# A change to a kernel

A Trainium2 kernel in raw Bass. Each change is traced through the code before it is run; then its result is given, and at the end why.

## The inputs

From the reference program:

~~~python
kernel_name = 'mk_sandwich_d1_jaxref_r8_140a74'
~~~

The reference program's inputs, by name, type and shape:

~~~text
L0_attn_x: float32 [2, 1024, 128]
L0_attn_wq: float32 [128, 1024]
L0_attn_wk_down: float32 [128, 64]
L0_attn_wv_down: float32 [128, 64]
L0_attn_wk_up: float32 [32, 128]
L0_attn_wv_up: float32 [32, 128]
L0_attn_wo: float32 [1024, 128]
L0_ffn_gate_weight: float32 [32, 128]
L0_ffn_gate_bias: float32 [32]
L0_ffn_w_gate: float32 [32, 128, 64]
L0_ffn_w_up: float32 [32, 128, 64]
L0_ffn_w_down: float32 [32, 64, 128]
L0_ffn_shared_w_gate: float32 [128, 64]
L0_ffn_shared_w_up: float32 [128, 64]
L0_ffn_shared_w_down: float32 [64, 128]
L0_ffn_anchor_w_gate: float32 [16, 128, 32]
L0_ffn_anchor_w_up: float32 [16, 128, 32]
L0_ffn_anchor_w_down: float32 [16, 32, 128]
~~~

## The kernel

This version passes the check below. Parts that the changes do not touch are left out, as marked.

~~~python
from contextlib import ExitStack
import concourse.bass as bass
from concourse import mybir
ACT = mybir.ActivationFunctionType
ALU = mybir.AluOpType
AX = mybir.AxisListType
F32 = mybir.dt.float32
F32R = mybir.dt.float32r
BF16 = mybir.dt.bfloat16
U32 = mybir.dt.uint32
P = 128
B, T, D = 2, 1024, 128
HEADS, GROUPS, HD, LAT = 8, 2, 128, 32
REP = HEADS // GROUPS
CH = 512
TPC = CH // P
CPB = T // CH
NCH = B * CPB
NT = B * T // P
SCALE = HD ** -0.5
EPS = 1e-5
QROWS = 3 * LAT
KROWS = QROWS + 3
MASK = -1e30
E, EI = 32, 64
L, LI = 16, 32
SI = 64
EG, ETOP, GTOP = 4, 6, 2
EPG = E // EG
ET, LT = E * EI // P, L * LI // P
MT = ET + LT + 1
WROWS = 3 * E + L
ROUTED_SCALE, ANCHOR_ALPHA = 0.2, 0.1
BIG = 3.0e38
SENTINEL = 3.2e38
CHUNKS = [(b, c if b == 0 else CPB - 1 - c) for b in range(B) for c in range(CPB)]
CHUNK = [CPB * b + c for b, c in CHUNKS]
BLOCKS = [(b, c, g) for b, c in CHUNKS for g in range(GROUPS)]
NB = len(BLOCKS)
SBANKS = 6
KTBUF = 3
EXP_LAG = 0
TAIL = 4
PV_LAG = 3
PV_STEP = 2
YL_LAG = 1
QRING = 3
MISC_KINDS = ("xT", "kproj", "vproj", "proj", "shift", "rb", "post_out", "post_T", "post_logits", "post_cwT", "fin_T")
ROUTE_STEPS = 9
PACE = 2
QUIET = ("load", "scale", "wsplit", "post_add", "fin_add")
TAKES = {"xn_mom": {"ln"}, "post_out": {"ln", "misc", "post"}, "fin_T": {"ln", "misc"}}
GIVES = {"xT": {"ln"}, "post_nrm": {"misc"}, "post_T": {"ln"}, "post_cwT": {"post"}, "fin_nrm": {"misc"}, "fin_add": {"ln"}}
def make_timeline():
    line = []
    slots = 0
    held = set()
    agenda = []
    def put(ev):
        line.append(ev)
        held.update(TAKES.get(ev[0], ()))
        held.difference_update(GIVES.get(ev[0], ()))
    def chain(*steps):
        agenda.append([slots + steps[0][0], list(steps)])
    def may(ev):
        needs = set(TAKES.get(ev[0], ()))
        if ev[0] in MISC_KINDS:
            needs.add("misc")
        return not needs & held
    def tick(limit=1, tensor=True):
        for c in list(agenda):
            while c[1] and c[0] <= slots and may(c[1][0][1]):
                ev = c[1][0][1]
                loud = ev[0] not in QUIET
                if loud and (limit == 0 or (ev[0] in MISC_KINDS and not tensor)):
                    break
                limit -= loud
                put(ev)
                c[1].pop(0)
                if c[1]:
                    c[0] = slots + c[1][0][0]
            if not c[1]:
                agenda.remove(c)
    def until(ev):
        nonlocal slots
        while ev not in line:
            slots += 1
            tick(2)
    def product():
        ev = pvs.pop(0)[1]
        n, kt, h = ev[1:]
        if n >= 1 and (kt, h) == (0, 0):
            until(("yl", n - 1))
        put(ev)
        if (kt, h) == (block_kts(n) - 1, 1):
            until(("rb", n))
            steps = [(YL_LAG, ("yl", n))]
            if BLOCKS[n][2] == GROUPS - 1:
                steps += post(n // GROUPS)
            agenda.insert(0, [slots + steps[0][0], steps])
    def slot(ev):
        nonlocal slots
        pair = ev if ev[0] == "pair" else None
        if pair:
            n = pair[1][1]
            until(("proj", n))
            for c in range(BLOCKS[n][1] + 1):
                until(("kproj", BLOCKS[n][0] * CPB + c))
            for step in pair[1:]:
                put(step)
        else:
            until(("shift", ev[1]))
            put(ev)
        slots += 1
        if pair:
            exps.append([slots + EXP_LAG, pair])
            if pair == p1(n)[-1]:
                scale = [(1, ("scale", n))] if BLOCKS[n][1] else []
                agenda.insert(0, [slots + EXP_LAG, [(0, ("split", n)), (1, ("shift", n)), *scale, (1, ("rs", n)), (2, ("rb", n))]])
        while exps and exps[0][0] <= slots:
            for step in exps.pop(0)[1][1:]:
                put(("exp", *step[1:]))
        if ev[0] == "p2" and ev[3] == 1:
            pvs.extend([slots + PV_LAG + PV_STEP * h, ("pv", ev[1], ev[2], h)] for h in range(2))
        due = bool(pvs) and pvs[0][0] <= slots
        if due:
            product()
        tick(1, not due)
    def post(m):
        return ([(1, ("post_out", m)), (2, ("post_mom", m)), (2, ("post_nrm", m)), (0, ("post_add", m)), (PACE, ("post_mom2", m)),
                 (PACE, ("post_nrm2", m)), (PACE, ("post_T", m)), (PACE, ("post_logits", m))]
                + [(PACE, ("route", m, r)) for r in range(ROUTE_STEPS)] + [(PACE, ("post_cwT", m))])
    def tokens(c):
        return [(1, ("xn_mom", c)), (2, ("xn_nrm", c)), (2, ("xT", c)), (2, ("kproj", c)), (2, ("vproj", c))]
    pvs = []
    exps = []
    def p1(n):
        c = BLOCKS[n][1]
        steps = [("p1", n, i, j, h) for i in range(TPC) for j in range(REP) for h in range(c + 1)]
        return [("pair", *steps[k:k + 2]) for k in range(0, len(steps), 2)]
    for ev in [("xn_mom", 0), ("xn_nrm", 0), ("xT", 0), ("setup_T",), ("kproj", 0), ("setup_am",), ("proj", 0), ("vproj", 0), ("load", 0)]:
        put(ev)
    chain((2, ("proj", 1)))
    chain(*tokens(1))
    chain(*tokens(2), *tokens(3))
    p1s = [ev for n in range(NB) for ev in p1(n)]
    p2s = [[("p2", n, kt, p) for kt in range(block_kts(n)) for p in range(2)] for n in range(NB)]
    done = 0
    def lead(upto):
        nonlocal done
        while done < upto:
            slot(p1s[done])
            done += 1
    lead(len(p1(0)))
    at, mark, goal = 0, 0, len(p1(0))
    for n in range(NB):
        if n in (2, 4):
            which = n // 2 - 1
            chain(*[(2, ("wsplit", which, t)) for t in range(0, MT, 3)], *([(0, ("load", 1))] if which == 0 else []))
        for x, ev in enumerate(p2s[n]):
            left = len(p2s[n]) - x
            if x == 0 and n == 0:
                agenda.insert(0, [slots, [(0, ("proj", 2))]])
            if left == TAIL // 2 and n + 3 < NB:
                agenda.insert(0, [slots, [(0, ("proj", n + 3))]])
            if left == TAIL and n >= 0:
                mark, goal = at, goal + (len(p1(n + 1)) if n + 1 < NB else 0)
            slot(ev)
            at += 1
            step = n if left > TAIL else n + 1
            more = len(p1(step + 1)) if step + 1 < NB else 0
            span = len(p2s[0]) - TAIL if step == 0 else len(p2s[min(step, NB - 1)])
            lead(goal + -(-more * (at - mark) // span))
    while pvs:
        slots += 1
        product()
    while any(c[1][0][1][0] == "yl" for c in agenda):
        slots += 1
        tick()
    for k in range(NCH * MT + 2):
        if k < NCH * MT:
            until(("post_cwT", k // MT))
            put(("gu", k // MT, k % MT))
        if k >= 2:
            m, t = divmod(k - 2, MT)
            put(("down", m, t))
            if t == MT - 1:
                put(("fin_copy", m))
                chain((2, ("fin_T", m)), (3, ("fin_mom", m)), (2, ("fin_nrm", m)), (0, ("fin_add", m)))
        slots += 2
        tick()
    while agenda:
        slots += 1
        tick()
    return line
def block_kts(n):
    return TPC * (BLOCKS[n][1] + 1)
TIMELINE = make_timeline()
SLOT = {ev: u for u, ev in enumerate(e for e in TIMELINE if e[0] in ("p1", "p2"))}
EXP = {("p1" if ev[0] == "exp" else "p2", *ev[1:]): k for k, ev in enumerate(e for e in TIMELINE if e[0] in ("exp", "p2"))}
P1_LAST = {ev[1]: ev for ev in SLOT if ev[0] == "p1"}
def place_scores():
    bank, before, users, at = {}, {}, [0] * SBANKS, 0
    for ev in SLOT:
        width = 2 if ev[0] == "p2" else 1
        assert at % width == 0
        bank[ev] = at
        before[ev] = max(users[at:at + width])
        users[at:at + width] = [EXP[ev] + 1] * width
        at = (at + width) % SBANKS
    return bank, before
BANK, EXPS_BEFORE = place_scores()
MISC = {ev: k for k, ev in enumerate(e for e in TIMELINE if e[0] in MISC_KINDS)}
P1 = {ev: k for k, ev in enumerate(e for e in TIMELINE if e[0] == "p1")}
PV = {ev: k for k, ev in enumerate(e for e in TIMELINE if e[0] == "pv")}
LN = {ev: k for k, ev in enumerate(e for e in TIMELINE if e[0] in ("xn_mom", "post_mom", "post_mom2", "fin_mom"))}
WSPLITS = range(0, MT, 3)
def build(nc, x, wq, wk_down, wv_down, wk_up, wv_up, wo, gate_weight, gate_bias, w_gate, w_up, w_down,
          shared_w_gate, shared_w_up, shared_w_down, anchor_w_gate, anchor_w_up, anchor_w_down, out):
    with ExitStack() as ctx:
        def sb(name, shape, dt=F32):
            return ctx.enter_context(nc.sbuf_tensor(name, shape, dt))
        def sem(name):
            return ctx.enter_context(nc.semaphore(name))
        x_sb = sb("x_sb", [P, NT, D])
        xT_hi = sb("xT_hi", [P, NT * P], F32R)
        xT_lo = sb("xT_lo", [P, NT * P], F32R)
        kst = sb("kst", [P, GROUPS, B * T], F32R)
        qst = sb("qst", [P, QRING, REP, CH], F32R)
        v_sb = sb("v_sb", [P, NT, GROUPS * LAT])
        q_hi = sb("q_hi", [P, CH], F32R)
        q_lo = sb("q_lo", [P, CH], F32R)
        k_hi = sb("k_hi", [GROUPS * LAT, CH], F32R)
        k_lo = sb("k_lo", [GROUPS * LAT, CH], F32R)
        probs = sb("probs", [P, KTBUF, REP, CH])
        ylat = sb("ylat", [P, GROUPS, CH])
        raw = sb("raw", [P, 3 * HEADS * HD])
        w_hi = sb("w_hi", [P, 2, MT, P], F32R)
        w_lo = sb("w_lo", [P, 2, MT, P], F32R)
        wd = sb("wd", [P, MT, D])
        wkv = sb("wkv", [P, P])
        wkv_hi = sb("wkv_hi", [P, P], F32R)
        wkv_lo = sb("wkv_lo", [P, P], F32R)
        small = sb("small", [E, 3, P])
        smallT = sb("smallT", [P, 3 * E])
        a_s = sb("a_s", [P, HEADS * LAT])
        a_hi = sb("a_hi", [P, HEADS * LAT], F32R)
        a_lo = sb("a_lo", [P, HEADS * LAT], F32R)
        m_sb = sb("m_sb", [P, GROUPS, D])
        gwT_hi = sb("gwT_hi", [P, E], F32R)
        gwT_lo = sb("gwT_lo", [P, E], F32R)
        bias = sb("bias", [P, E])
        ident = sb("ident", [P, P])
        ident_bf = sb("ident_bf", [P, P], BF16)
        mask1 = sb("mask1", [P, P], BF16)
        mask2 = sb("mask2", [P, P], BF16)
        sel = sb("sel", [WROWS, MT - 1, P], BF16)
        anchor_lo = sb("anchor_lo", [P, L])
        lower = sb("lower", [P, EG, EG])
        half = sb("half", [P, 1])
        nmax_h = sb("nmax_h", [P, 2, TPC, REP, CPB])
        sums_h = sb("sums_h", [P, 2, TPC, REP, CPB])
        nmax = sb("nmax", [P, TPC, REP])
        scales = sb("scales", [P, TPC, REP, CPB])
        scaled = sb("scaled", [P, TPC, REP, CPB])
        sums = sb("sums", [P, TPC, REP])
        rsum = sb("rsum", [P, TPC, REP])
        rsum_w = sb("rsum_w", [P, TPC, REP, LAT])
        nm_rest = sb("nm_rest", [P, 2, TPC, REP])
        nm3 = sb("nm3", [P, TPC, 3, REP], BF16)
        shift_rows = sb("shift_rows", [3 * REP, 2, CH], F32R)
        rb = sb("rb", [P, 2, CH])
        stats = sb("stats", [P, TPC, 6])
        mv = sb("mv", [P, TPC, 2])
        var_eps = sb("var_eps", [P, TPC])
        rstd = sb("rstd", [P, TPC])
        normed = sb("normed", [P, TPC, D])
        enx = sb("enx", [P, TPC, E])
        score = sb("score", [P, TPC, E])
        biased = sb("biased", [P, TPC, E])
        top_g = sb("top_g", [P, TPC, EG, 8])
        gscore = sb("gscore", [P, TPC, EG])
        above = sb("above", [P, TPC, EG, EG])
        ties = sb("ties", [P, TPC, EG, EG])
        rank = sb("rank", [P, TPC, EG])
        gtake = sb("gtake", [P, TPC, EG])
        gout = sb("gout", [P, TPC, EG])
        cand = sb("cand", [P, TPC, E + 2])
        cand_rep = sb("cand_rep", [P, TPC, E + 2])
        top8 = sb("top8", [P, TPC, 8])
        top_at = sb("top_at", [P, TPC, 8], U32)
        best = sb("best", [P, TPC])
        wsum = sb("wsum", [P, TPC])
        cw = sb("cw", [P, 2, TPC, E])
        dist = sb("dist", [P, 2, TPC, L])
        weights = sb("weights", [P, TPC, WROWS], BF16)
        cwT = sb("cwT", [WROWS, NCH, CH], BF16)
        moe = probs[:].rearrange("p a j n -> p (a j) n")
        oT = moe[:, 6, :]
        y_out = ylat[:].rearrange("p r (t d) -> p r t d", d=D)
        wq_sb = raw[:, 0:HEADS * HD]
        wo_sb = raw[:, HEADS * HD:2 * HEADS * HD].rearrange("p (h d) -> p h d", d=D)
        wqT = raw[:, 2 * HEADS * HD:3 * HEADS * HD].rearrange("p (h d) -> p h d", d=D)
        w_raw = raw[:, 0:MT * P].rearrange("p (t c) -> p t c", c=P)
        ps = ctx.enter_context(nc.psum_tensor("ps", [P, 6, CH], F32))
        acc = ctx.enter_context(nc.psum_tensor("acc", [P, CH], F32))
        misc = ctx.enter_context(nc.psum_tensor("misc", [P, CH], F32))
        misc_bf = misc[:].bitcast(BF16)
        def keys_of(ev):
            _, n, i, j, h = ev
            return CH if h < BLOCKS[n][1] else P * (i + 1)
        x_in = [sem(f"x_in{c}") for c in range(NCH)]
        kv_w_in = sem("kv_w_in")
        up_w_in = sem("up_w_in")
        attn_w_in = sem("attn_w_in")
        bias_in = sem("bias_in")
        gu_w_in = sem("gu_w_in")
        down_w_in = sem("down_w_in")
        consts = sem("consts")
        var_ready = sem("var_ready")
        rstd_ready = sem("rstd_ready")
        normed_ready = sem("normed_ready")
        wT_full = sem("wT_full")
        wqT_ready = sem("wqT_ready")
        small_ready = sem("small_ready")
        am_full = sem("am_full")
        setup_done = sem("setup_done")
        wkv_ready = sem("wkv_ready")
        resid_ready = sem("resid_ready")
        misc_full = sem("misc_full")
        misc_free = sem("misc_free")
        hi_ready = sem("hi_ready")
        lo_ready = sem("lo_ready")
        k_in = [sem(f"k_in{c}") for c in range(NCH)]
        q_in = [sem(f"q_in{r}") for r in range(QRING)]
        shift_in = [sem(f"shift_in{r}") for r in range(QRING)]
        slot_full = sem("slot_full")
        slot_free = sem("slot_free")
        nmax_ready = sem("nmax_ready")
        scales_due = sem("scales_due")
        scales_ready = sem("scales_ready")
        nm3_ready = sem("nm3_ready")
        rsum_ready = sem("rsum_ready")
        shift_ready = sem("shift_ready")
        pv_done = sem("pv_done")
        ylat_ready = sem("ylat_ready")
        logits_read = sem("logits_read")
        weights_ready = sem("weights_ready")
        cwT_ready = sem("cwT_ready")
        split_done = sem("split_done")
        anchors_scaled = sem("anchors_scaled")
        gu_full = sem("gu_full")
        silu_ready = sem("silu_ready")
        h_ready = sem("h_ready")
        down_done = sem("down_done")
        oT_ready = sem("oT_ready")
        y_ready = sem("y_ready")
        y_stored = [sem(f"y_stored{r}") for r in range(2)]
        vec_link = sem("vec_link")
        pool_link = sem("pool_link")
        HILO = {ev: k for k, ev in enumerate(e for e in TIMELINE if e[0] in ("xT", "kproj", "proj", "post_T"))}
        x_rows = x.rearrange("b t d -> (b t) d").rearrange("(n p) d -> p n d", p=P)
        out_rows = out.rearrange("b t d -> (b t) d").rearrange("(n p) d -> p n d", p=P)
        block = ctx.enter_context(nc.Block())
        @block.sync
        def _(sp):
            def load_inner(experts, anchors, shared):
                sp.dma_start(w_raw[:, 0:ET, :].rearrange("p t (e i) -> p (t e) i", i=EI), experts.rearrange("e d i -> d e i")).then_inc(gu_w_in, 16)
                sp.dma_start(w_raw[:, ET:ET + LT, :].rearrange("p t (e i) -> p (t e) i", i=LI), anchors.rearrange("e d i -> d e i")).then_inc(gu_w_in, 16)
                for r in range(2):
                    sp.dma_start(w_raw[:, MT - 1, SI * r:SI * r + SI], shared).then_inc(gu_w_in, 16)
            for c in range(NCH):
                if c == 1:
                    sp.dma_start(wkv[:, 0:GROUPS * LAT], wk_down).then_inc(kv_w_in, 16)
                    sp.dma_start(wkv[:, GROUPS * LAT:], wv_down).then_inc(kv_w_in, 16)
                    sp.dma_start(small[:, 0, :], wk_up).then_inc(up_w_in, 16)
                    sp.dma_start(small[:, 1, :], wv_up).then_inc(up_w_in, 16)
                    sp.dma_start(small[:, 2, :], gate_weight).then_inc(up_w_in, 16)
                    sp.dma_start(wq_sb, wq).then_inc(attn_w_in, 16)
                    sp.dma_start(wo_sb, wo.rearrange("(h p) d -> p h d", p=P)).then_inc(attn_w_in, 16)
                sp.dma_start(x_sb[:, TPC * c:TPC * c + TPC, :], x_rows[:, TPC * c:TPC * c + TPC, :]).then_inc(x_in[c], 16)
            sp.dma_start(bias[:], gate_bias.partition_broadcast(P)).then_inc(bias_in, 16)
            sp.dma_start(wd[:, 0:ET, :], w_down.rearrange("e i d -> (e i) d").rearrange("(t p) d -> p t d", p=P)).then_inc(down_w_in, 16)
            sp.dma_start(wd[:, ET:ET + LT, :], anchor_w_down.rearrange("e i d -> (e i) d").rearrange("(t p) d -> p t d", p=P)).then_inc(down_w_in, 16)
            sp.dma_start(wd[0:SI, MT - 1, :], shared_w_down).then_inc(down_w_in, 16)
            for ev in TIMELINE:
                kind = ev[0]
                if ev == ("load", 0):
                    sp.wait_ge(setup_done, 1)
                    load_inner(w_gate, anchor_w_gate, shared_w_gate)
                elif ev == ("load", 1):
                    sp.wait_ge(split_done, len(WSPLITS))
                    load_inner(w_up, anchor_w_up, shared_w_up)
                elif kind == "kproj":
                    c = ev[1]
                    sp.wait_ge(lo_ready, HILO[ev] + 1)
                    for g in range(GROUPS):
                        rows = slice(LAT * g, LAT * g + LAT)
                        for r, part in enumerate((k_hi, k_lo, k_hi)):
                            sp.dma_start(kst[LAT * r:LAT * r + LAT, g, CH * c:CH * c + CH].bitcast(F32), part[rows, :].bitcast(F32)).then_inc(k_in[c], 16)
                elif kind == "proj":
                    n = ev[1]
                    sp.wait_ge(lo_ready, HILO[ev] + 1)
                    if n >= QRING:
                        last = n - QRING
                        sp.wait_ge(slot_full, SLOT["p2", last, block_kts(last) - 1, 1] + 1)
                    for r, part in enumerate((q_hi, q_hi, q_lo)):
                        for j in range(REP):
                            sp.dma_start(qst[LAT * r:LAT * r + LAT, n % QRING, j, :].bitcast(F32), part[LAT * j:LAT * j + LAT, :].bitcast(F32)).then_inc(q_in[n % QRING], 16)
                elif kind == "shift":
                    n = ev[1]
                    sp.wait_ge(shift_ready, n + 1)
                    for r in range(3):
                        sp.dma_start(qst[QROWS + r:QROWS + r + 1, n % QRING, :, :].bitcast(F32), shift_rows[REP * r:REP * r + REP, n % 2, :].bitcast(F32)).then_inc(shift_in[n % QRING], 16)
                elif kind == "fin_add":
                    m = ev[1]
                    sp.wait_ge(y_ready, m + 1)
                    sp.dma_start(out_rows[:, TPC * CHUNK[m]:TPC * CHUNK[m] + TPC, :], y_out[:, m % 2]).then_inc(y_stored[m % 2], 16)
            for r in range(2):
                sp.wait_ge(y_stored[r], 16 * (NCH // 2))
        @block.gpsimd
        def _(pool):
            links = [0]
            def link(ins):
                links[0] += 1
                ins.then_inc(pool_link, 1)
                pool.wait_ge(pool_link, links[0])
            link(nc.gpsimd.memset(ident[:], 0.0))
            nc.gpsimd.affine_select(out=ident[:], in_=ident[:], compare_op=ALU.not_equal, fill=1.0, base=0,
                                    pattern=[[-1, P]], channel_multiplier=1).then_inc(consts, 1)
            nc.gpsimd.memset(half[:], -0.5).then_inc(consts, 1)
            def rstd_of(ev):
                pool.wait_ge(var_ready, LN[ev] + 1)
                link(nc.gpsimd.tensor_scalar(var_eps[:], mv[:, :, 1], EPS, None, ALU.add))
                nc.gpsimd.tensor_tensor(rstd[:], var_eps[:], half[:].to_broadcast([P, TPC]), ALU.pow).then_inc(rstd_ready, 1)
            pool.wait_ge(consts, 2)
            rstd_of(("xn_mom", 0))
            link(nc.gpsimd.memset(ident_bf[:], 0.0))
            nc.gpsimd.affine_select(out=ident_bf[:], in_=ident_bf[:], compare_op=ALU.not_equal, fill=1.0, base=0,
                                    pattern=[[-1, P]], channel_multiplier=1).then_inc(consts, 1)
            link(nc.gpsimd.memset(mask1[:], 0.0))
            nc.gpsimd.affine_select(out=mask1[:], in_=mask1[:], compare_op=ALU.is_ge, fill=MASK, base=0,
                                    pattern=[[-1, P]], channel_multiplier=1).then_inc(consts, 1)
            link(nc.gpsimd.memset(mask2[:], 0.0))
            nc.gpsimd.affine_select(out=mask2[:], in_=mask2[:], compare_op=ALU.is_ge, fill=MASK, base=0,
                                    pattern=[[1, P]], channel_multiplier=-1).then_inc(consts, 1)
            pool.wait_ge(consts, 5)
            nc.gpsimd.memset(kst[QROWS:KROWS, :, :].bitcast(F32), 1.0).then_inc(consts, 1)
            pool.wait_ge(consts, 6)
            rstd_of(("xn_mom", 1))
            link(nc.gpsimd.memset(sel[:], 0.0))
            for part in range(3):
                v = sel[:, 0:ET, :].rearrange("p t (e i) -> p t e i", e=2)
                link(nc.gpsimd.affine_select(out=v, in_=v, compare_op=ALU.not_equal, fill=1.0, base=-E * part,
                                             pattern=[[-2, ET], [-1, 2], [0, EI]], channel_multiplier=1))
            v = sel[:, ET:ET + LT, :].rearrange("p t (e i) -> p t e i", e=P // LI)
            nc.gpsimd.affine_select(out=v, in_=v, compare_op=ALU.not_equal, fill=1.0, base=-3 * E,
                                    pattern=[[-(P // LI), LT], [-1, P // LI], [0, LI]], channel_multiplier=1).then_inc(consts, 1)
            nc.gpsimd.iota(anchor_lo[:], pattern=[[E // L, L]], base=0, channel_multiplier=0,
                           allow_small_or_imprecise_dtypes=True).then_inc(consts, 1)
            link(nc.gpsimd.memset(lower[:], 0.0))
            nc.gpsimd.affine_select(out=lower[:], in_=lower[:], compare_op=ALU.is_ge, fill=1.0, base=0,
                                    pattern=[[-1, EG], [1, EG]], channel_multiplier=0).then_inc(consts, 1)
            nc.gpsimd.memset(cand[:, :, E:E + 2], SENTINEL).then_inc(consts, 1)
            pool.wait_ge(down_w_in, 48)
            nc.gpsimd.tensor_scalar(wd[:, ET:ET + LT, :], wd[:, ET:ET + LT, :], ANCHOR_ALPHA, None, ALU.mult).then_inc(anchors_scaled, 1)
            for ev in TIMELINE:
                kind = ev[0]
                if ev in LN and ev not in (("xn_mom", 0), ("xn_mom", 1)):
                    rstd_of(ev)
                elif kind == "post_add":
                    m = ev[1]
                    rows = x_sb[:, TPC * CHUNK[m]:TPC * CHUNK[m] + TPC, :]
                    pool.wait_ge(normed_ready, NORMED["post_nrm", m] + 1)
                    nc.gpsimd.tensor_tensor(rows, rows, normed[:], ALU.add).then_inc(resid_ready, 1)
                elif kind == "fin_add":
                    m = ev[1]
                    pool.wait_ge(normed_ready, NORMED["fin_nrm", m] + 1)
                    if m >= 2:
                        pool.wait_ge(y_stored[m % 2], 16 * (m // 2))
                    nc.gpsimd.tensor_tensor(y_out[:, m % 2], x_sb[:, TPC * CHUNK[m]:TPC * CHUNK[m] + TPC, :], normed[:], ALU.add).then_inc(y_ready, 1)
                elif kind == "wsplit":
                    _, a, t = ev
                    if t == 0:
                        pool.wait_ge(gu_w_in, 16 * 4 * (a + 1))
                    ts = slice(t, min(MT, t + 3))
                    link(nc.gpsimd.tensor_copy(w_hi[:, a, ts, :], w_raw[:, ts, :]))
                    nc.gpsimd.tensor_tensor(w_lo[:, a, ts, :], w_raw[:, ts, :], w_hi[:, a, ts, :].bitcast(F32), ALU.subtract).then_inc(split_done, 1)
        CONSTS = 10
        @block.scalar
        def _(act):
            def evacuate_hi(ev, dst, src):
                act.wait_ge(misc_full, MISC[ev] + 1)
                nc.scalar.activation(dst, src, ACT.Copy).then_inc(hi_ready, 1)
            for ev in TIMELINE:
                kind = ev[0]
                if kind == "setup_T":
                    act.wait_ge(wT_full, 2)
                    nc.scalar.activation(wqT, ps[:, 0:2, :].rearrange("p a (h d) -> p (a h) d", d=D), ACT.Copy).then_inc(wqT_ready, 1)
                elif kind in ("xT", "post_T"):
                    c = ev[1] if kind == "xT" else CHUNK[ev[1]]
                    evacuate_hi(ev, xT_hi[:, CH * c:CH * c + CH], misc[:])
                elif kind == "kproj":
                    c = ev[1]
                    if c >= 1:
                        act.wait_ge(k_in[c - 1], 16 * 3 * GROUPS)
                    evacuate_hi(ev, k_hi[:], misc[0:GROUPS * LAT, :])
                elif kind == "proj":
                    n = ev[1]
                    if n >= 1:
                        act.wait_ge(q_in[(n - 1) % QRING], 16 * 3 * REP * ((n - 1) // QRING + 1))
                    evacuate_hi(ev, q_hi[:], misc[:])
                elif kind == "exp":
                    _, n, i, j, h = ev
                    p1 = ("p1", *ev[1:])
                    scores = ps[:, BANK[p1], 0:keys_of(p1)]
                    act.wait_ge(nmax_ready, P1[p1] + 1)
                    nc.scalar.activation(scores, scores, ACT.Exp, bias=nmax_h[:, n % 2, i, j, h:h + 1],
                                         accum_out=sums_h[:, n % 2, i, j, h:h + 1]).then_inc(slot_free, 1)
                elif kind == "scale":
                    act.wait_ge(scales_due, SCALED[ev] + 1)
                    nc.scalar.activation(scales[:], scales[:], ACT.Exp).then_inc(scales_ready, 1)
                elif kind == "p2":
                    _, n, kt, p = ev
                    u = SLOT[ev]
                    off = P * max(0, kt - TPC * BLOCKS[n][1])
                    k = PV["pv", n, kt, 0] // 2
                    act.wait_ge(slot_full, u + 1)
                    if k >= KTBUF:
                        act.wait_ge(pv_done, 2 * (k - KTBUF + 1))
                    nc.scalar.activation(probs[:, k % KTBUF, 2 * p:2 * p + 2, off:CH], ps[:, BANK[ev]:BANK[ev] + 2, 0:CH - off], ACT.Exp).then_inc(slot_free, 1)
                elif kind == "post_logits":
                    act.wait_ge(misc_full, MISC[ev] + 1)
                    nc.scalar.activation(enx[:].rearrange("p t e -> p (t e)"), misc[:, 0:TPC * E], ACT.Exp, scale=-1.0).then_inc(logits_read, 1)
                elif kind == "gu":
# ... lines 536 to 539 left out
                    if k == 0:
                        act.wait_ge(pv_done, len(PV))
                    nc.scalar.activation(moe[0:rows, k % 2, :], ps[0:rows, 3 * (k % 2), :], ACT.Silu).then_inc(silu_ready, 1)
                elif kind == "fin_copy":
                    m = ev[1]
# ... lines 545 to 549 left out
        def _(dve):
            links = [0]
            def link(ins):
                links[0] += 1
                ins.then_inc(vec_link, 1)
                dve.wait_ge(vec_link, links[0])
            def moments(src):
                for t in range(TPC):
                    last = nc.vector.bn_stats(stats[:, t, :], src[:, t, :])
                link(last)
                for t in range(TPC):
                    last = nc.vector.bn_aggr(mv[:, t, :], stats[:, t, :])
                last.then_inc(var_ready, 1)
# ... lines 563 to 579 left out
            def evacuate_lo(ev, dst, src, hi):
                dve.wait_ge(misc_full, MISC[ev] + 1)
                dve.wait_ge(hi_ready, HILO[ev] + 1)
                nc.vector.tensor_tensor(dst, src, hi.bitcast(F32), ALU.subtract).then_inc(lo_ready, 1)
            def halves(dst_hi, dst_lo, src):
                link(nc.vector.tensor_copy(dst_hi, src))
                return nc.vector.tensor_tensor(dst_lo, src, dst_hi.bitcast(F32), ALU.subtract)
            for ev in TIMELINE:
# ... lines 588 to 601 left out
                elif kind == "setup_am":
# ... lines 603 to 607 left out
                    dve.wait_ge(am_full, 2)
                    nc.vector.tensor_copy(m_sb[:].rearrange("p g d -> p (g d)"), ps[:, 4, 0:GROUPS * D]).then_inc(setup_done, 1)
                elif kind == "xT":
                    c = ev[1]
                    evacuate_lo(ev, xT_lo[:, CH * c:CH * c + CH], misc[:], xT_hi[:, CH * c:CH * c + CH])
                elif kind == "kproj":
                    c = ev[1]
                    evacuate_lo(ev, k_lo[:], misc[0:GROUPS * LAT, :], k_hi[:])
                elif kind == "proj":
                    n = ev[1]
                    evacuate_lo(ev, q_lo[:], misc[:], q_hi[:])
                elif kind == "vproj":
                    c = ev[1]
                    dve.wait_ge(misc_full, MISC[ev] + 1)
                    nc.vector.tensor_copy(v_sb[:, TPC * c:TPC * c + TPC, :].rearrange("p t l -> p (t l)"),
                                          misc[:, 0:TPC * GROUPS * LAT]).then_inc(misc_free, 1)
                elif kind == "p1":
                    _, n, i, j, h = ev
# ... lines 626 to 628 left out
                elif kind == "split":
# ... lines 630 to 632 left out
                    if BLOCKS[n][1]:
                        link(nc.vector.tensor_tensor(nmax[:], nmax_h[:, n % 2, :, :, 0], nmax_h[:, n % 2, :, :, 1], ALU.min))
                        left = nmax[:]
                        nc.vector.tensor_tensor(scales[:], nmax[:].unsqueeze(3).to_broadcast([P, TPC, REP, CPB]),
                                                nmax_h[:, n % 2], ALU.subtract).then_inc(scales_due, 1)
                    if n >= 1:
                        dve.wait_ge(misc_full, MISC["shift", n - 1] + 1)
                    for part in range(3):
                        ins = nc.vector.tensor_copy(nm3[:, :, part, :], left)
# ... lines 642 to 646 left out
                        left = nm_rest[:, part]
                elif kind == "shift":
                    n = ev[1]
                    dve.wait_ge(misc_full, MISC[ev] + 1)
                    if n >= 2:
                        dve.wait_ge(shift_in[(n - 2) % QRING], 48 * ((n - 2) // QRING + 1))
                    nc.vector.tensor_copy(shift_rows[:, n % 2, :], misc[0:3 * REP, :]).then_inc(shift_ready, 1)
                elif kind == "rs":
                    n = ev[1]
# ... lines 656 to 663 left out
                    if n >= 1:
                        dve.wait_ge(misc_full, MISC["rb", n - 1] + 1)
                    nc.vector.tensor_copy(rsum_w[:], rsum[:].unsqueeze(3).to_broadcast([P, TPC, REP, LAT])).then_inc(rsum_ready, 1)
                elif kind == "rb":
                    n = ev[1]
# ... lines 669 to 672 left out
                elif kind == "yl":
# ... lines 674 to 676 left out
                    dve.wait_ge(misc_free, FREED["rb", n] + 1)
                    if n >= GROUPS:
                        dve.wait_ge(misc_full, MISC["post_out", n // GROUPS - 1] + 1)
                    nc.vector.tensor_tensor(ylat[:, g, :], acc[:], rb[:, n % 2, :], ALU.mult).then_inc(ylat_ready, 1)
                elif kind == "post_mom":
                    m = ev[1]
                    dve.wait_ge(misc_full, MISC["post_out", m] + 1)
                    moments(misc[:].rearrange("p (t d) -> p t d", d=D))
                elif kind == "post_nrm":
# ... lines 686 to 766 left out
                elif kind == "gu":
# ... lines 768 to 774 left out
                    if t == MT - 1:
                        nc.vector.tensor_tensor(moe[0:rows, 4 + k % 2, :], moe[0:rows, k % 2, :], ps[0:rows, bank + 1, :], ALU.mult).then_inc(h_ready, 1)
                    else:
                        link(nc.vector.tensor_tensor(moe[:, 2 + k % 2, :], moe[:, k % 2, :], ps[:, bank + 1, :], ALU.mult))
                        nc.vector.tensor_tensor(moe[:, 4 + k % 2, :], moe[:, 2 + k % 2, :], ps[:, bank + 2, :], ALU.mult).then_inc(h_ready, 1)
                elif kind == "fin_mom":
                    m = ev[1]
# ... lines 782 to 787 left out
        def _(pe):
            def misc_turn(ev):
# ... lines 790 to 792 left out
                before = MISC_ORDER[k - 1]
                if before[0] in ("xT", "kproj", "proj", "post_T"):
                    pe.wait_ge(lo_ready, HILO[before] + 1)
                elif before[0] == "shift":
                    pe.wait_ge(shift_ready, before[1] + 1)
                elif before[0] == "post_logits":
                    pe.wait_ge(logits_read, before[1] + 1)
                elif before[0] == "post_cwT":
                    pe.wait_ge(cwT_ready, before[1] + 1)
                elif before[0] in ("post_out", "fin_T"):
                    pe.wait_ge(normed_ready, NORMED[before[0].replace("out", "nrm").replace("T", "nrm"), before[1]] + 1)
                else:
                    pe.wait_ge(misc_free, FREED[before] + 1)
            def three(dst, lhs, rhs):
                nc.tensor.matmul(dst, lhs[0], rhs[0], start=True, stop=False)
                nc.tensor.matmul(dst, lhs[0], rhs[1], start=False, stop=False)
                return nc.tensor.matmul(dst, lhs[1], rhs[0], start=False, stop=True)
            for ev in TIMELINE:
# ... lines 811 to 820 left out
                elif kind == "setup_am":
# ... lines 822 to 826 left out
                    for h in range(HEADS):
                        g, j = h // REP, h % REP
                        last = nc.tensor.matmul(ps[LAT * j:LAT * j + LAT, 4, D * g:D * g + D], smallT[:, E:E + LAT], wo_sb[:, h, :], start=True, stop=True)
                    last.then_inc(am_full, 1)
# ... lines 831 to 846 left out
                elif kind == "vproj":
                    c = ev[1]
                    misc_turn(ev)
                    wv = slice(GROUPS * LAT, 2 * GROUPS * LAT)
                    for t in range(TPC):
                        cols = slice(CH * c + P * t, CH * c + P * t + P)
                        last = three(misc[:, GROUPS * LAT * t:GROUPS * LAT * (t + 1)], (xT_hi[:, cols], xT_lo[:, cols]), (wkv_hi[:, wv], wkv_lo[:, wv]))
                    last.then_inc(misc_full, 1)
                elif kind == "proj":
                    n = ev[1]
                    b, c, g = BLOCKS[n]
                    m = CPB * b + c
                    cols = slice(CH * m, CH * m + CH)
                    heads = slice(REP * LAT * g, REP * LAT * (g + 1))
                    misc_turn(ev)
                    if n == 0:
# ... lines 863 to 865 left out
                elif kind == "p1":
                    _, n, i, j, h = ev
                    b, c, g = BLOCKS[n]
                    if (i, j, h) == (0, 0, 0):
                        pe.wait_ge(q_in[n % QRING], 16 * 3 * REP * (n // QRING + 1))
                        for cc in range(c + 1):
                            pe.wait_ge(k_in[CPB * b + cc], 16 * 3 * GROUPS)
                        pe.wait_ge(consts, 6)
                    if EXPS_BEFORE[ev]:
                        pe.wait_ge(slot_free, EXPS_BEFORE[ev])
                    at = T * b + CH * h
                    keys = keys_of(ev)
                    last = nc.tensor.matmul(ps[:, BANK[ev], 0:keys], qst[0:QROWS, n % QRING, j, P * i:P * i + P], kst[0:QROWS, g, at:at + keys],
                                            start=True, stop=(h < c))
                    if h == c:
                        last = nc.tensor.matmul(ps[:, BANK[ev], P * i:P * i + P], ident_bf[:], mask1[:], start=False, stop=True)
                    last.then_inc(slot_full, 1)
                elif kind == "shift":
                    n = ev[1]
                    misc_turn(ev)
                    pe.wait_ge(nm3_ready, n + 1)
                    for i in range(TPC):
                        last = nc.tensor.matmul(misc[0:3 * REP, P * i:P * i + P], nm3[:, i].rearrange("p a j -> p (a j)"), ident_bf[:], start=True, stop=True)
                    last.then_inc(misc_full, 1)
                elif kind == "rb":
# ... lines 891 to 896 left out
                elif kind == "p2":
# ... lines 898 to 902 left out
                    if (kt, p) == (0, 0):
                        pe.wait_ge(shift_in[n % QRING], 48 * (n // QRING + 1))
                    pe.wait_ge(slot_free, EXPS_BEFORE[ev])
                    at = T * b + P * kt
                    for r in range(2):
                        j = 2 * p + r
                        last = nc.tensor.matmul(ps[:, BANK[ev] + r, 0:CH - off], kst[0:KROWS, g, at:at + P], qst[0:KROWS, n % QRING, j, off:CH], start=True, stop=not diag)
                        if diag:
                            last = nc.tensor.matmul(ps[:, BANK[ev] + r, 0:P], ident_bf[:], mask2[:], start=False, stop=True)
                    last.then_inc(slot_full, 1)
                elif kind == "pv":
# ... lines 914 to 922 left out
                    if kt == 0:
                        for cc in range(c + 1):
                            pe.wait_ge(misc_free, FREED["vproj", CPB * b + cc] + 1)
                    for j in range(REP):
                        last = nc.tensor.matmul(acc[LAT * j:LAT * j + LAT, cols], v_sb[:, (T // P) * b + kt, LAT * g:LAT * g + LAT], probs[:, k % KTBUF, j, cols],
                                                start=(kt == 0 and h == 0), stop=(kt == block_kts(n) - 1 and h == 1))
                    last.then_inc(pv_done, 1)
                elif kind == "post_out":
                    m = ev[1]
                    misc_turn(ev)
                    pe.wait_ge(ylat_ready, GROUPS * (m + 1))
                    for t in range(TPC):
                        for g in range(GROUPS):
                            last = nc.tensor.matmul(misc[:, D * t:D * t + D], ylat[:, g, P * t:P * t + P], m_sb[:, g, :], start=(g == 0), stop=(g == GROUPS - 1))
                    last.then_inc(misc_full, 1)
                elif kind == "post_logits":
# ... lines 939 to 970 left out
                elif kind == "down":
# ... lines 972 to 978 left out
                    if t == 0 and m >= 1:
                        pe.wait_ge(oT_ready, m)
                    nc.tensor.matmul(acc[:], wd[0:rows, t, :], moe[0:rows, 4 + k % 2, :], start=(t == 0), stop=(t == MT - 1)).then_inc(down_done, 1)
                elif kind == "fin_T":
                    m = ev[1]
# ... lines 984 to 988 left out
MISC_ORDER = sorted(MISC, key=MISC.get)
FREED = {ev: k for k, ev in enumerate(e for e in MISC_ORDER if e[0] in ("vproj", "rb"))}
SCALED = {ev: k for k, ev in enumerate(e for e in TIMELINE if e[0] == "scale")}
NORMED_ORDER = [e for e in TIMELINE if e[0] in ("xn_nrm", "post_nrm", "post_nrm2", "fin_nrm")]
NORMED = {ev: k for k, ev in enumerate(NORMED_ORDER)}
_NAMES = ["attn_x", "attn_wq", "attn_wk_down", "attn_wv_down", "attn_wk_up", "attn_wv_up", "attn_wo", "ffn_gate_weight", "ffn_gate_bias",
          "ffn_w_gate", "ffn_w_up", "ffn_w_down", "ffn_shared_w_gate", "ffn_shared_w_up", "ffn_shared_w_down", "ffn_anchor_w_gate",
          "ffn_anchor_w_up", "ffn_anchor_w_down"]
def kernel(**inputs):
# ... lines 998 to 1002 left out
    for name in _NAMES:
        a = np.ascontiguousarray(inputs[f"L0_{name}"])
        arrays[f"in_{name}"] = a
        args.append(nc.dram_tensor(f"in_{name}", a.shape, mybir.dt.from_np(a.dtype), kind="ExternalInput").ap())
    args.append(nc.dram_tensor("result", (B, T, D), F32, kind="ExternalOutput").ap())
# ... lines 1008 to 1011 left out
~~~

## The check

Each version is built for the chip and then run in the instruction-level simulator with its race detector on. The run must end, and the outputs must be finite and agree with the reference within bounds. A version can fail by a data race, a semaphore race, a deadlock, NaN or inf, wrong values, a read of memory that it has not written, or a refusal by the build. The simulator fills memory that was never written with NaN and refuses most reads of bytes that still belong to an earlier tile.

## Change 1, to the kernel above

~~~diff
--- before.py
+++ after.py
@@ -47,7 +47,7 @@
 QRING = 3
 MISC_KINDS = ("xT", "kproj", "vproj", "proj", "shift", "rb", "post_out", "post_T", "post_logits", "post_cwT", "fin_T")
 ROUTE_STEPS = 9
-PACE = 2
+PACE = 3
 QUIET = ("load", "scale", "wsplit", "post_add", "fin_add")
 TAKES = {"xn_mom": {"ln"}, "post_out": {"ln", "misc", "post"}, "fin_T": {"ln", "misc"}}
 GIVES = {"xT": {"ln"}, "post_nrm": {"misc"}, "post_T": {"ln"}, "post_cwT": {"post"}, "fin_nrm": {"misc"}, "fin_add": {"ln"}}
@@ -94,6 +94,8 @@
         put(ev)
         if (kt, h) == (block_kts(n) - 1, 1):
             until(("rb", n))
+            if n >= GROUPS:
+                until(("post_out", n // GROUPS - 1))
             steps = [(YL_LAG, ("yl", n))]
             if BLOCKS[n][2] == GROUPS - 1:
                 steps += post(n // GROUPS)
~~~

### Trace

1. Hunk 1: `PACE` goes from 2 to 3, which stretches 14 steps of every `post(m)` chain (`post_mom2` to `post_cwT`). It alters TIMELINE order only, hence misc turns and all semaphore counts. Hunk 2: `product()` now runs `until(("post_out", n // GROUPS - 1))` before it queues `("yl", n)` for n>=2. It touches the order of ylat writes against post_out reads.

2. Does hunk 2 hang the builder or deadlock the chip? For even n `post_out` follows `yl(n-1)` in its chain, and pv(n,0,0) has already forced `yl(n-1)`; for odd n the `until` at n-1 has already placed it. Its holds (ln, misc, post) are released by steps that `until` keeps ticking. DVE's yl wait on `MISC["post_out", ...]` therefore names an earlier event. Closed.

3. What else uses ylat? `y_out = ylat[:]...`: GpSimd's fin_add(0) writes `y_out[:, 0]`, the bytes of `ylat[:, 0, :]`. post_out(3) reads `ylat[:, g, ...]` for g=0,1. GpSimd waits on `normed_ready` only (`if m >= 2` adds y_stored). So post_out(3) has to precede fin_T(0) in TIMELINE. Both take "ln", but post_out(3) also needs "post", which post_cwT(2) gives. The question is where post_cwT(2) falls.

4. Slot counts from the loop: pairs are 8,8,16,16,16,16,8,8 and p2 steps the same. Up to relative offset, block 3's last p2 is slot 115 and its last pv slot 120. yl(3) takes 121; 122 is a pv slot, so post_out(1) takes 123. Then mom 125, nrm 127, mom2 130, nrm2 133, and post_T is due 136 but goes at 137 (even slots carry pv, `tensor` false).

5. post_logits(1) is due 140. Slots 140 to 147 go to pv or to split, shift, rs, proj(7) and rb of block 5; 148 and 149 carry pv; it lands at 150. At 152 pv(5,0,0) forces yl(4), adding a slot; route 0 goes at 153. Routes follow at 156, 159, 162, 165, 168, 171, 174, 177. post_cwT(1) goes at 180.

6. Block 5's last pv is at 177 and yl(5) at 178, so post_out(2) now waits for "post". Slot 181 has pv and split(7), 182 shift(7), 183 pv and rs(7); post_out(2) goes at 184. mom is 186, nrm 188. pv(7,0,0) at 191 forces yl(6) and rb(7) at 192, and mom2 follows at 192. nrm2 is due 195. The last attention tick is 194; `while pvs` runs 195 to 199 with no tick, and slot 200 is spent on yl(7). The new `until` is already satisfied for n=6 and n=7.

7. Gate/up loop: each k adds 2 slots and one tick, so a step due +3 lands every second k. nrm2(2) k=0, post_T k=2, logits k=4, routes k=6 to 22, post_cwT(2) due k=24. MT = 16+4+1 = 21, so down(0,20) and `chain((2, ("fin_T", 0)), ...)` come at k=22. That tick's single loud place goes to route 8. At k=23 cwT is not due (2 of 3 slots), ln and misc are free, and fin_T(0) is placed.

8. fin_T(0) holds misc and ln. fin_mom(0) comes at k=25, fin_nrm(0) and the quiet fin_add(0) at k=26, post_cwT(2) at k=27, post_out(3) at k=28. The loop's `until(("post_cwT", k // MT))` asks for block 2 only at k=42. With PACE 2 the same steps land each k and post_cwT(2) is well before k=22.

9. Is there a wait that still orders these? PE's post_out(3) waits on `ylat_ready` 8 (met after yl(7)) and, through the misc turn, on `cwT_ready`. The printed waits include no `y_ready` on PE. `misc_turn` is partly left out, but its branches show the previous user's semaphore. GpSimd does not wait for post_out(3) before writing. The Trainium skill's architecture overview says engines run in parallel and synchronise only through semaphores. GpSimd's write of `ylat[:, 0, :]` and PE's read are unordered; if the write lands first, post_out(3) takes final outputs as attention latents.

10. Could post_out(3) still come first? It needs post_cwT(2) by the k=22 tick; the count misses by one two-iteration step, so a slip in the hand count could undo it. An earlier post(1) delay would only worsen it.

11. First fault expected: fin_add(0) on GpSimd racing post_out(3) on PE over ylat, with wrong values behind it. No hang ranks ahead. The forecast is a data race, with the schedule arithmetic as the main uncertainty.

Verdict before the run: it fails with a data race (chance of passing: 27 in 100).

### Result

The version failed with a data race.

~~~text
RaceCondition: Single-core race (core 0)
READ(ylat) without proper synchronization with prior op WRITE(ylat) which is Pool instruction #79, but this READ is only synchronized with Pool instructions through #78.
Prior Instruction I-404 :  PL TensorTensor wait:S[normed_ready]>=11 out=[dt.float32@ylat_set:[[1024, 128], [1, 512]]] in=[dt.float32@x_sb_set:[[2048, 128], [1, 512]], dt.float32@normed_set:[[512, 128], [1, 512]]] op=AluOpType.add  update:S[y_ready]++1
Current Instruction I-5225 :  PE Matmult wait:S[ylat_ready]>=8 out=[dt.float32@misc_set:[[512, 128], [1, 128]]] in=[dt.float32@m_sb_set:[[256, 128], [1, 128]], dt.float32@ylat_set:[[1024, 128], [1, 128]]] start_tensor_calc=True stop_tensor_calc=False tile_size=(128, 128) tile_position=(0, 0) 
~~~

## Trying a fix

Steps 3, 7, 8 and 9 found it: `normed_ready` 11 gates GpSimd's `fin_add(0)` write of 512 `ylat` values, and PE's `post_out(3)` read, wait `ylat_ready` 8, covers Pool only through #78, not #79. A repair can place `post_out(3)` before `fin_T(0)`.

~~~diff
--- before.py
+++ after.py
@@ -189,4 +189,5 @@
             if t == MT - 1:
                 put(("fin_copy", m))
+                until(("post_out", NCH - 1))
                 chain((2, ("fin_T", m)), (3, ("fin_mom", m)), (2, ("fin_nrm", m)), (0, ("fin_add", m)))
         slots += 2
~~~

`post_out(3)` now precedes every fin chain; its misc result feeds the normalisation that `fin_T(0)` awaits, so `fin_add` follows the reads of both ylat halves. `until` can finish: yl(7) is placed, and ticks release "post" through `post_cwT(2)`. The risk is `fin_T(0)` waiting for ln until `post_T(3)`, by count near k=31, before `fin_copy(1)` at k=43 reuses oT. Left-out waits and a hidden second fault remain smaller risks. Chance of passing: 88 in 100.

The patched version passed the check.

The run confirms that the new `until` removes the race and lets the schedule end; it was not run on a chip. The fault is cured: `post_out(3)` now precedes every `fin_T`, with `PACE = 3` and the other hunk kept. The k=31 count was not tested. The write named in the message is of 512 values in each of 128 partitions. What goes is the place of `fin_T(0)` before `post_cwT(2)` and `post_out(3)`; the steps that the new `until` places up to `post_out(3)` also have no gate/up or down step between them. A GpSimd wait on `misc_full` before `fin_add` is likely another place.

## Why change 1 failed

The rule, from the code and the Trainium skill's architecture overview, is that engines are ordered only by semaphores, and an alias adds none. Before the change, timeline order on PE made the semaphores that lead to Pool's write cover the earlier reads as well. With `PACE = 3`, `post_cwT(2)` and so `post_out(3)` come after `fin_T(0)`, and those semaphores no longer cover the read. The change's own `until` concerns an earlier `post_out` and does not help. A chip would be harmed (not run): `post_out(3)` would likely take finished outputs as latents, and a mere wait after the write would keep that error.

The trace in hindsight. Steps 3 and 8 decided it, one with the alias of `y_out` and `ylat`, the other with the order of `fin_add(0)` and `post_out(3)`; both hold. The loop arithmetic of steps 7 and 8 recounts. The attention slot numbers of steps 5 and 6 were not recounted in full, but the message bears out the order they lead to and settles step 10's doubt. Step 9 leaned partly on the left-out `misc_turn`; the message shows that it gives no ordering with Pool's write. The hang asked about in step 2 did not appear, and the patched version, with one more `until`, ended too.

To carry over. When a change alters the pacing of a generated schedule, list the buffers that are views of one another and check that each reuse between engines is held by a semaphore, since an order that only the generator's timing gave can reverse.
